# A change to a kernel

A Trainium2 kernel in raw Bass for eight cores. Each change is traced through the code before it is run; then its result is given, and at the end why.

## The inputs

The reference program's inputs, by name, type and shape, before any split over the cores:

~~~text
x: float32 [32, 256, 256]
cond_1024: float32 [32, 256]
L0_cond_router_w: float32 [8, 256]
L0_cond_router_t_w: float32 [8, 256]
L0_cond_router_bias: float32 [8]
L0_cond_sw1: float32 [512, 256]
L0_cond_sw3: float32 [512, 256]
L0_cond_sw2: float32 [256, 512]
L0_cond_rw1: float32 [8, 128, 256]
L0_cond_rw2: float32 [8, 256, 128]
L1_cond_Wx: float32 [256, 256]
L1_cond_Wh: float32 [256, 256]
L1_cond_b: float32 [256]
~~~

## The kernel

This version passes the check below. Parts that the changes do not touch are left out, as marked.

~~~python
from contextlib import ExitStack
import concourse.bass as bass
from concourse import mybir
F32 = mybir.dt.float32
F32R = mybir.dt.float32r
F16 = mybir.dt.float16
ALU = mybir.AluOpType
ACT = mybir.ActivationFunctionType
AX = mybir.AxisListType
P = 128
CORES = 8
BATCH, TIME, DIM = 32, 256, 256
SEQS = BATCH // CORES
EXPERTS = 8
HIDDEN_SHARED = 512
KT = DIM // P
STEPS = 64
CHUNKS = TIME // STEPS
TOK = STEPS * SEQS
SHARED = HIDDEN_SHARED // P
BLOCKS = SHARED + EXPERTS
TILES = 2 * SHARED + EXPERTS
EPS = 1e-9
Z_SCALE = 2.0 ** 8
COND = 0
RW = COND + KT * SEQS
RT = RW + KT * EXPERTS
RB = RT + KT * EXPERTS
RANK = RB + EXPERTS
EYE = RANK + EXPERTS
WH = EYE + P
S_COLS = WH + KT * DIM
ROUTE_TILES = [(0, TOK // P), (TOK // P, CHUNKS * TOK // P)]
LATER_TILES = ROUTE_TILES[1][1] - ROUTE_TILES[1][0]
LOGIT_CHUNKS = [(0, 1), (1, 3), (3, 4)]
LOGIT_OPS, ROUTER_OPS = 2, 25
UP_BANKS = 3
UNITS = ("T0 T1 T2 T3 T4 T5 D0 T6 T7 D1 T8 D2 T9 D3 T10 T11 D4 T12 D5 T13 D6 T14 D7 T15 "
         "D8 D9 D10 D11").split()
UNIT_COLS = KT * P
UNIT_MMS = 6
CHUNK_MMS = len(UNITS) * UNIT_MMS
WX = len(UNITS) * UNIT_COLS
W_COLS = WX + KT * DIM
EDGES = [0, 1, *range(2, W_COLS // UNIT_COLS + 1, 2)]
PIECES = [(a * UNIT_COLS, b * UNIT_COLS) for a, b in zip(EDGES, EDGES[1:])]
X_AFTER = 5
LOW_ROW = 32
BIAS_MMS = KT
INPUT_MMS = BIAS_MMS * 3 * KT
INPUT_LAG = 3
AHEAD, BEHIND = 2, 4
WARM_UPS = 9
# ... lines 54 to 71 left out
RATE, INPUT_RATE = 3, 2
MORE_STEPS = 8
BLOCK_STEPS, INPUT_STEPS, IDLE_STEPS = plan()
def work_tables(c):
    pe, act, dve = {}, {}, {}
    tile_step = {}
    for mm, t in enumerate(BLOCK_STEPS[c]):
        unit, n = UNITS[mm // UNIT_MMS], mm % UNIT_MMS
        pe.setdefault(t, []).append((unit[0], int(unit[1:]), n))
        if unit[0] == "T" and n == UNIT_MMS - 1:
            tile_step[int(unit[1:])] = t
    made = []
    for b in range(BLOCKS):
        if b < SHARED:
# ... lines 86 to 88 left out
            made.append(max(gate + 3, value + 1))
        else:
            tile = tile_step[b + SHARED]
            act.setdefault(tile + 1, []).append(("squash", b))
            made.append(tile + 2)
        dve.setdefault(made[b], []).append(("product", b))
    for b in range(BLOCKS):
        split = made[b] + (2 if made[b] + 1 in act else 1)
        act.setdefault(split, []).append(("high", b))
        dve.setdefault(split + 1, []).append(("low", b))
# ... lines 99 to 103 left out
    for n, t in enumerate(INPUT_STEPS[c]):
        pe.setdefault(t, []).append(("I", n, 0))
    return pe, act, dve
PE_WORK, ACT_WORK, DVE_WORK = zip(*([{}] * 3 if c == 0 else work_tables(c) for c in range(CHUNKS)))
FIRST_PE = (
# ... lines 109 to 112 left out
FIRST_ACT = (
    "x0 w0 router w1 w2 w3 w4 squash0 copy_logits0 x1 w5 x2 squash1 scores0 high0 w6 x3 squash2 high1 "
    "copy_logits1 w7 w8 w9 squash3 copy_logits2 high2 w10 w11 high3 w12 scores1 squash4 squash5 w13 w14 "
    "squash6 bias high4 high5 squash7 w15 wh high6 high7 squash8 high8 squash9 high9 squash10 squash11 "
    "high10 high11 residual_high0 residual_high1"
).split()
FIRST_DVE = (
# ... lines 120 to 122 left out
    "first_route11 first_route12 first_route13 first_route14 half_silu3 first_route15 product3 "
    "first_route16 low2 first_route17 first_route18 later_route0 first_route19 later_route1 first_route20 "
    "low3 first_route21 first_route22 later_route2 first_route23 later_route3 first_route24 later_route4 "
    "later_route5 split_gates later_route6 later_route7 later_route8 later_route9 product4 product5 "
    "later_route10 bias low4 low5 product6 product7 low_w15 low6 low7 product8 wh later_route11 low8 "
    "product9 later_route12 later_route13 later_route14 low9 product10 later_route15 later_route16 "
    "product11 low10 later_route17 low11 later_route18 later_route19 later_route20 later_route21 "
    "later_route22 residual0 residual1 later_route23 residual_low0 later_route24 residual_low1 copy_gates"
).split()
FIRST_POOL = (
    "low_w2 low_w3 low_w5 low_w6 low_w7 low_w8 low_w9 low_w10 low_w11 low_w12 low_w13 low_w14"
).split()
def parted(step):
    what = step.rstrip("0123456789")
    return what, int(step[len(what):] or 0)
OUT_SLOTS = (4, 8)
LATE_STEPS = 8
EARLY_SLOTS = (STEPS - LATE_STEPS + 2, STEPS - LATE_STEPS + 4)
def moe_rnn(nc, x_in, w_in, s_in, b_in, scratch, out):
    with ExitStack() as ctx:
        def sb(name, shape, dt=F32):
            return ctx.enter_context(nc.sbuf_tensor(name, shape, dt))
        def pb(name, shape):
            return ctx.enter_context(nc.psum_tensor(name, shape, F32))
        def sem(name):
            return ctx.enter_context(nc.semaphore(name))
        probe = sb("probe", [P, 1])
        w_raw = sb("w_raw", [P, W_COLS])
        w_hi = sb("w_hi", [P, W_COLS], F32R)
        w_lo = sb("w_lo", [P, W_COLS], F32R)
        small = sb("small", [P, S_COLS])
        x = sb("x", [P, CHUNKS, KT, TOK])
        x_hi = sb("x_hi", [P, CHUNKS, KT, TOK], F32R)
        x_lo = sb("x_lo", [P, CHUNKS, KT, TOK], F32R)
        x1 = [sb(f"x1_{p}", [P, KT, TOK]) for p in range(2)]
        x1_hi = sb("x1_hi", [P, KT, TOK], F32R)
        x1_lo = sb("x1_lo", [P, KT, TOK], F32R)
        gate_bc = [sb(f"gate_bc{p}", [P, TOK // P, EXPERTS, P]) for p in range(2)]
        g = [sb(f"g{i}", [P, TOK]) for i in range(BLOCKS)]
        u = [sb(f"u{i}", [P, TOK]) for i in range(2)]
        hs = [sb(f"hs{i}", [P, TOK]) for i in range(4)]
        hs_hi = [sb(f"hs_hi{i}", [P, TOK], F32R) for i in range(6)]
        hs_lo = [sb(f"hs_lo{i}", [P, TOK], F32R) for i in range(6)]
        cond_t = sb("cond_t", [P, KT, P])
        cond_s = sb("cond_s", [P, KT * SEQS])
        wh_hi = sb("wh_hi", [P, KT * DIM], F16)
        wh_lo = sb("wh_lo", [P, KT * DIM], F16)
        state_parts = [sb(f"state_parts{i}", [P, KT, 2 * SEQS], F16) for i in range(4)]
        h = [sb(f"h{p}", [P, KT, TOK]) for p in range(2)]
        b_raw = sb("b_raw", [LOW_ROW + 1, DIM])
        b_parts = sb("b_parts", [P, DIM], F32R)
        ones = sb("ones", [P, TOK], F32R)
        rw_pad = sb("rw_pad", [P, KT, P], F32R)
        t_bias = sb("t_bias", [P, EXPERTS])
        route_sb = sb("route_sb", [2 * EXPERTS, CHUNKS * TOK])
        comb_t = sb("comb_t", [LATER_TILES * EXPERTS, P])
        per_token = {n: sb(n, [P, CHUNKS * TOK // P, EXPERTS])
                     for n in ("logit", "score", "sel", "hit", "first", "second", "comb")}
        per_tile = {n: sb(n, [P, CHUNKS * TOK // P]) for n in ("top", "den", "inv", "big")}
        gate_twice = sb("gate_twice", [P, TOK // P, LOW_ROW + EXPERTS])
        gate_parts = sb("gate_parts", [LOW_ROW + EXPERTS, TOK], F32R)
        pick = sb("pick", [LOW_ROW + EXPERTS, EXPERTS], F32R)
        rec = [pb(f"rec{p}", [P, 512]) for p in range(2)]
        spare = [pb(f"spare{i}", [P, 512]) for i in range(2)]
        up = [pb(f"up{i}", [P, 512]) for i in range(UP_BANKS)]
        acc = pb("acc", [P, KT, TOK])
        logit_banks = [rec[0], spare[0], rec[1]]
        turned = spare[1]
        first_gates, later_gates = rec[0], spare[0]
        spread = [bank_[:, n * TOK:(n + 1) * TOK] for bank_ in (rec[0], *spare, rec[1])
                  for n in range(2)]
        probe_set = sem("probe_set")
        small_loaded = sem("small_loaded")
        wh_loaded = sem("wh_loaded")
        b_loaded = sem("b_loaded")
        x_loaded = [sem(f"x_loaded{c}") for c in range(CHUNKS)]
        w_loaded = [sem(f"w_loaded{i}") for i in range(len(PIECES))]
        comb_stored = sem("comb_stored")
        picks_made = sem("picks_made")
        picks_cleared = sem("picks_cleared")
        gate_twice_cleared = sem("gate_twice_cleared")
        gate_hi_done = sem("gate_hi_done")
        gate_lo_done = sem("gate_lo_done")
        gate_spread = sem("gate_spread")
        gate_loaded = [sem(f"gate_loaded{c}") for c in range(CHUNKS)]
# ... lines 208 to 240 left out
        ones_set = sem("ones_set")
        b_hi_done = sem("b_hi_done")
        b_lo_done = sem("b_lo_done")
        first_high_done = sem("first_high_done")
        z_done = sem("z_done")
        h_hi_done = sem("h_hi_done")
        h_done = sem("h_done")
        h_lo_done = sem("h_lo_done")
        out_done = sem("out_done")
        block = ctx.enter_context(nc.Block())
        def z(t, m=None, steps=1):
            bank, at = rec[(t // STEPS) % 2], (t % STEPS) * SEQS
            if m is not None:
                return bank[:, m * TOK + at:m * TOK + at + steps * SEQS]
            return bank[:, 0:KT * TOK].rearrange("p (m n) -> p m n", m=KT)[:, :, at:at + SEQS]
        def state_columns(t):
            return slice((t % STEPS) * SEQS, (t % STEPS + 1) * SEQS)
        def high_part(t):
            return state_parts[(t - 1) % 4][:, :, SEQS:2 * SEQS]
        def low_part(t):
            return state_parts[t % 4][:, :, 0:SEQS]
        def up_bank(c, tile):
            return up[(c * TILES + tile) % UP_BANKS][:, 0:TOK]
        def weight_piece(col):
            return next(i for i, (a, b) in enumerate(PIECES) if a <= col < b)
        @block.sync
        def _(sp):
            sp.dma_start(x[:, 0], x_in[:, 0]).then_inc(x_loaded[0], 16)
            for n, (a, b) in enumerate(PIECES):
                sp.dma_start(w_raw[:, a:b], w_in[:, a:b]).then_inc(w_loaded[n], 16)
                if X_AFTER <= n + 1 < X_AFTER + CHUNKS - 1:
                    c = n + 2 - X_AFTER
                    sp.dma_start(x[:, c], x_in[:, c]).then_inc(x_loaded[c], 16)
            sp.dma_start(small[:, WH:], s_in[:, WH:]).then_inc(wh_loaded, 16)
            sp.wait_ge(b_cleared, 2)
            for row in (0, LOW_ROW):
                sp.dma_start(b_raw[row:row + 1, :], b_in).then_inc(b_loaded, 16)
            def gates_out():
                sp.wait_ge(comb_copied, 1)
                sp.dma_start(scratch[:, :], comb_t[:, :]).then_inc(comb_stored, 16)
                sp.wait_ge(comb_stored, 16)
            def gates_in(c):
                rows = scratch[(c - 1) * 2 * EXPERTS:c * 2 * EXPERTS, :].rearrange("(o r) n -> o (r n)", o=1)
                sp.dma_start(gate_bc[c % 2][:, :, :, :].rearrange("p s e n -> p (s e n)"),
                             rows.broadcast_to([P, EXPERTS * TOK])).then_inc(gate_loaded[c], 16)
            def store(c, k, cols):
                sp.dma_start(out[:, c, k, cols], x1[c % 2][:, k, cols]).then_inc(out_stored, 16)
            gates_out()
            gates_in(1)
            gates_in(2)
            for c in range(CHUNKS - 1):
                if 1 <= c and c + 2 < CHUNKS:
                    sp.wait_ge(hs_done, (c + 1) * BLOCKS)
                    gates_in(c + 2)
                for k in range(KT):
                    sp.wait_ge(out_done, c * KT + k + 1)
                    store(c, k, slice(0, TOK))
            late = TOK - LATE_STEPS * SEQS
            for k in range(KT):
                sp.wait_ge(out_done, (CHUNKS - 1) * KT + k + 1)
                store(CHUNKS - 1, k, slice(0, late))
            sp.wait_ge(out_done, CHUNKS * KT + 1)
            store(CHUNKS - 1, slice(0, KT), slice(late, TOK))
            sp.wait_ge(out_stored, 16 * (KT * CHUNKS + 1))
        @block.tensor
        def _(pe):
            def mm(dst, w, v, start=False, stop=False):
                return pe.matmul(dst, w, v, start=start, stop=stop, skip_group_check=True)
            def time_bias():
                pe.wait_ge(cond_tiled, 1)
                for k in range(KT):
                    ins = mm(turned[:, 0:EXPERTS], cond_t[:, k, :],
                             small[:, RT + k * EXPERTS:RT + (k + 1) * EXPERTS], k == 0, k == KT - 1)
                ins.then_inc(t_bias_done, 1)
            def logits(n):
                a, b = LOGIT_CHUNKS[n]
                pe.wait_ge(rw_lo_done, 1)
                pe.wait_ge(x_lo_done, b)
                dst = logit_banks[n][:, 0:(b - a) * TOK].rearrange("p (c n) -> p c n", c=b - a)
                for part in (x_hi, x_lo):
                    for k in range(KT):
                        ins = mm(dst, rw_pad[:, k, :], part[:, a:b, k, :], part is x_hi and k == 0,
                                 part is x_lo and k == KT - 1)
                ins.then_inc(route_done, 1)
            def turn_logits(i):
                pe.wait_ge(t_bias_copied, 1)
                if i == 0:
                    pe.wait_ge(route_copied, 1)
                else:
                    pe.wait_ge(route_copied, len(LOGIT_CHUNKS))
                    pe.wait_ge(router_step[0], LOGIT_OPS)
                for n in range(*ROUTE_TILES[i]):
                    ins = pe.transpose(turned[:, n * 2 * EXPERTS:(n + 1) * 2 * EXPERTS],
                                       route_sb[:, n * P:(n + 1) * P],
                                       small[0:2 * EXPERTS, EYE:EYE + 2 * EXPERTS])
                ins.then_inc(turned_done, 1)
            def turn_gates(i):
# ... lines 338 to 340 left out
                if i == 0:
                    for n in range(a, b):
                        ins = pe.transpose(first_gates[0:LOW_ROW + EXPERTS, n * P:(n + 1) * P], gate_twice[:, n, :],
                                           small[:, EYE:EYE + P])
                else:
                    pe.wait_ge(hs_done, BLOCKS)
                    ins = pe.transpose(later_gates[0:LATER_TILES * EXPERTS, 0:P],
                                       comb[:, a:b, :].rearrange("p t e -> p (t e)"), small[:, EYE:EYE + P])
                ins.then_inc(comb_turned[i], 1)
            def spread_gates(n):
# ... lines 351 to 359 left out
                for e in (2 * n, 2 * n + 1):
                    rows = pick[:, e:e + 1].broadcast_to([LOW_ROW + EXPERTS, P])
                    ins = mm(spread[e], rows, gate_parts[:, :], e % 2 == 0, True)
                ins.then_inc(gate_spread, 1)
            def weights_ready(col):
                pe.wait_ge(w_lo_done[weight_piece(col)], 1)
            def parts_ready(part, half, col):
                if half == 0 and part == 0:
                    pe.wait_ge(w_hi_done, weight_piece(col) + 1)
                if half == 0 and part == 2:
                    weights_ready(col)
            def up_wait(c, i):
                back, prev = divmod(c * TILES + i - UP_BANKS, TILES)
                if back >= 0:
                    if prev >= 2 * SHARED:
                        pe.wait_ge(act_done, back * BLOCKS + prev - SHARED + 1)
                    elif prev % 2:
                        pe.wait_ge(hs_done, back * BLOCKS + prev // 2 + 1)
                    else:
                        pe.wait_ge(u_done, back * SHARED + prev // 2 + 1)
# ... lines 380 to 393 left out
            def down_mm(c, b, n):
                part, m = divmod(n, KT)
                col = UNITS.index(f"D{b}") * UNIT_COLS + m * P
                if n == 0:
                    pe.wait_ge(hs_hi_done, c * BLOCKS + b + 1)
                    if b == 0 and c > 0:
                        pe.wait_ge(x1_done, c * KT)
                if part == 2 and m == 0:
                    pe.wait_ge(hs_lo_done, c * BLOCKS + b + 1)
                if c == 0 and n == 0:
                    weights_ready(col)
                w = w_lo if part == 1 else w_hi
                v = hs_lo[b % 6] if part == 2 else hs_hi[b % 6]
                ins = mm(acc[:, m, :], w[:, col:col + P], v[:, :], b == 0 and n == 0, b == BLOCKS - 1 and part == 2)
                if n == UNIT_MMS - 1:
                    ins.then_inc(block_done, 1)
            def bias_mm(c, m):
                if c == 0 and m == 0:
                    pe.wait_ge(ones_set, 1)
                    pe.wait_ge(b_lo_done, 1)
                    pe.wait_ge(hs_done, BLOCKS)
                mm(rec[c % 2][:, m * TOK:(m + 1) * TOK], b_parts[:, m * P:(m + 1) * P], ones[:, :], m == 0)
            def input_mm(c, n):
                k, part, m = n // (3 * KT), n // KT % 3, n % KT
                col = WX + k * DIM + m * P
                if part == 0 and m == 0:
                    if c == 0:
                        weights_ready(col)
                    pe.wait_ge(x1_hi_done, c * KT + k + 1)
                if part == 2 and m == 0:
                    pe.wait_ge(x1_lo_done, c * KT + k + 1)
                w = w_lo if part == 1 else w_hi
                v = x1_lo if part == 2 else x1_hi
                ins = mm(rec[c % 2][:, m * TOK:(m + 1) * TOK], w[:, col:col + P], v[:, k, :])
                if n == INPUT_MMS - 1:
                    ins.then_inc(input_done, 1)
            def moe(c, t):
                for what, i, n in PE_WORK[c].get(t, ()):
                    if what == "T":
                        up_mm(c, i, n)
                    if what == "D":
                        down_mm(c, i, n)
                    if what == "I" and i < BIAS_MMS:
                        bias_mm(c, i)
                    elif what == "I":
                        input_mm(c, i - BIAS_MMS)
            def wh(part, k, m):
                return part[:, k * DIM + m * P:k * DIM + (m + 1) * P]
            def start_state():
                pe.wait_ge(wh_loaded, 16)
                pe.wait_ge(cond_scaled, 1)
                for m in range(KT):
                    for k in range(KT):
                        mm(z(0, m), small[:, WH + k * DIM + m * P:WH + k * DIM + (m + 1) * P],
                           cond_s[:, k * SEQS:(k + 1) * SEQS])
            def weights_low(t):
                if t + 2 < TIME:
                    pe.wait_ge(h_hi_done, t + 2)
                else:
                    pe.wait_ge(h_done, t + 1)
                for m in range(KT):
                    for k in range(KT):
                        mm(z(t + 1, m), wh(wh_lo, k, m), high_part(t)[:, k, :])
            def weights_high(t):
                pe.wait_ge(h_lo_done, t + 1)
                if (t + 2) % STEPS:
                    for m in range(KT):
                        for k in range(KT):
                            ins = mm(z(t + 1, m, 2), wh(wh_hi, k, m), state_parts[t % 4][:, k, :])
                else:
                    for m in range(KT):
                        for k in range(KT):
                            ins = mm(z(t + 1, m), wh(wh_hi, k, m), low_part(t)[:, k, :])
                ins.then_inc(z_done, 1)
                if (t + 2) % STEPS == 0 and t + 2 < TIME:
                    first_high(t + 1)
            def first_high(t):
                for m in range(KT):
                    for k in range(KT):
                        ins = mm(z(t + 1, m), wh(wh_hi, k, m), high_part(t)[:, k, :])
                ins.then_inc(first_high_done, 1)
            pe.wait_ge(ones_set, 1)
            for _ in range(WARM_UPS):
                mm(acc[:, :, :], ones[:, 0:P],
                   ones[:, :].rearrange("p (o n) -> p o n", o=1).broadcast_to([P, KT, TOK]), True)
            for what, n in map(parted, FIRST_PE):
                if what == "time_bias":
# ... lines 481 to 498 left out
                    start_state()
                if what == "inputs":
                    for mm_ in range(INPUT_MMS):
                        input_mm(0, mm_)
            moe(1, -2)
            pe.wait_ge(wh_lo_done, 1)
            pe.wait_ge(h_done, 1)
            first_high(0)
            moe(1, -1)
            for t in range(TIME - 1):
                weights_low(t)
                weights_high(t)
                for c in range(1, CHUNKS):
                    moe(c, t)
                for _ in range(IDLE_STEPS.count(t)):
                    mm(spare[0][:, 0:TOK], ones[:, 0:P], ones[:, :], True)
        @block.scalar
        def _(act):
            def split_w(n):
                a, b = PIECES[n]
                act.wait_ge(w_loaded[n], 16)
                if a < WX:
                    act.copy(w_hi[:, a:b], w_raw[:, a:b]).then_inc(w_hi_done, 1)
                else:
                    act.activation(w_hi[:, a:b], w_raw[:, a:b], ACT.Copy, scale=Z_SCALE).then_inc(w_hi_done, 1)
            def split_wh():
                act.wait_ge(wh_loaded, 16)
                act.activation(wh_hi[:, :], small[:, WH:WH + KT * DIM], ACT.Copy, scale=Z_SCALE).then_inc(wh_hi_done, 1)
            def split_x(c):
                act.wait_ge(x_loaded[c], 16)
                act.copy(x_hi[:, c], x[:, c]).then_inc(x_hi_done, 1)
            def split_router():
                act.wait_ge(rw_cleared, 1)
                act.wait_ge(small_loaded, 16)
                act.copy(rw_pad[:, :, 0:EXPERTS], small[:, RW:RW + KT * EXPERTS].rearrange("p (k e) -> p k e", k=KT)
                         ).then_inc(rw_hi_done, 1)
            def split_bias():
                act.wait_ge(b_cleared, 2)
                act.wait_ge(b_loaded, 32)
                act.activation(b_parts[0:LOW_ROW + 1, :], b_raw[:, :], ACT.Copy, scale=Z_SCALE).then_inc(b_hi_done, 1)
            def copy_logits(n):
                act.wait_ge(route_done, n + 1)
                a, b = (c * TOK for c in LOGIT_CHUNKS[n])
                act.copy(route_sb[:, a:b], logit_banks[n][0:2 * EXPERTS, 0:b - a]).then_inc(route_copied, 1)
            def scores(i):
                a, b = ROUTE_TILES[i]
                act.wait_ge(router_step[i], LOGIT_OPS)
                act.activation(per_token["score"][:, a:b, :], per_token["logit"][:, a:b, :], ACT.Sigmoid
                               ).then_inc(score_done, 1)
            def squash(c, b):
                tile = 2 * b if b < SHARED else b + SHARED
                act.wait_ge(up_done, c * TILES + tile + 1)
                if c > 0:
                    act.wait_ge(hs_done, (c - 1) * BLOCKS + b + 1)
                if b < SHARED:
                    ins = act.activation(g[b][:, :], up_bank(c, tile), ACT.Tanh, scale=0.5)
                else:
                    ins = act.activation(g[b][:, :], up_bank(c, tile), ACT.Gelu)
                ins.then_inc(act_done, 1)
            def high(c, b):
                act.wait_ge(hs_done, c * BLOCKS + b + 1)
                if c * BLOCKS + b >= 6:
                    act.wait_ge(block_done, c * BLOCKS + b - 5)
                act.copy(hs_hi[b % 6][:, :], hs[b % 4][:, :]).then_inc(hs_hi_done, 1)
            def high_x1(c, k):
                act.wait_ge(x1_done, c * KT + k + 1)
                if c > 0:
                    act.wait_ge(input_done, c)
                act.copy(x1_hi[:, k, :], x1[c % 2][:, k, :]).then_inc(x1_hi_done, 1)
            def moe(c, t):
                for what, b in ACT_WORK[c].get(t, ()):
                    if what == "squash":
                        squash(c, b)
                    if what == "high":
                        high(c, b)
                    if what == "high_x1":
                        high_x1(c, b)
            def state_high(t):
                if t == 1 or t % STEPS == 0 and t > 0:
                    act.wait_ge(first_high_done, t // STEPS + 1)
                act.activation(high_part(t), z(t), ACT.Tanh, scale=1.0 / Z_SCALE).then_inc(h_hi_done, 1)
            def state(t):
                if t > 0:
                    act.wait_ge(z_done, t)
                c = t // STEPS
                if t % STEPS == 0 and c >= 2:
                    act.wait_ge(out_done, (c - 1) * KT)
                act.activation(h[c % 2][:, :, state_columns(t)], z(t), ACT.Tanh, scale=1.0 / Z_SCALE
                               ).then_inc(h_done, 1)
            act.dma_start(small[:, 0:WH], s_in[:, 0:WH]).then_inc(small_loaded, 16)
            act.wait_ge(probe_set, 1)
            act.activation(probe[:, :], probe[:, :], ACT.Sigmoid)
            for what, n in map(parted, FIRST_ACT):
                if what == "router":
                    split_router()
                if what == "x":
                    split_x(n)
                if what == "w":
                    split_w(n)
                if what == "wh":
                    split_wh()
                if what == "bias":
                    split_bias()
                if what == "copy_logits":
                    copy_logits(n)
                if what == "scores":
                    scores(n)
                if what == "squash":
                    squash(0, n)
                if what == "high":
                    high(0, n)
                if what == "residual_high":
                    high_x1(0, n)
            act.wait_ge(input_done, 1)
            state_high(0)
            state(0)
            state_high(1)
            moe(1, -1)
            for t in range(TIME - 1):
                state(t + 1)
                if t + 2 < TIME - 1:
                    state_high(t + 2)
                for c in range(1, CHUNKS):
                    moe(c, t)
        @block.gpsimd
        def _(pool):
            pool.memset(probe[:, :], 0.0).then_inc(probe_set, 1)
            pool.memset(ones[:, :].bitcast(F32), 1.0).then_inc(ones_set, 1)
            pool.memset(rw_pad[:, :, :].bitcast(F32), 0.0).then_inc(rw_cleared, 1)
            pool.memset(b_parts[:, :].bitcast(F32), 0.0).then_inc(b_cleared, 1)
            pool.memset(b_raw[:, :], 0.0).then_inc(b_cleared, 1)
            pool.memset(pick[:, :].bitcast(F32), 0.0).then_inc(picks_cleared, 1)
            pool.memset(gate_twice[:, :, :], 0.0).then_inc(gate_twice_cleared, 1)
            def low_w(n):
                a, b = PIECES[n]
                pool.wait_ge(w_hi_done, n + 1)
                pool.tensor_tensor(w_lo[:, a:b], w_raw[:, a:b], w_hi[:, a:b].bitcast(F32), ALU.subtract
                                   ).then_inc(w_lo_done[n], 1)
            pool.wait_ge(small_loaded, 16)
            pool.tensor_copy(cond_t[:, :, :].rearrange("p k (t b) -> p k t b", b=SEQS),
                             small[:, COND:COND + KT * SEQS].rearrange("p (k o b) -> p k o b", k=KT, o=1)
                             .broadcast_to([P, KT, P // SEQS, SEQS])).then_inc(cond_tiled, 1)
            for _, n in map(parted, FIRST_POOL):
                low_w(n)
        @block.vector
        def _(dve):
            def low_w(n):
                a, b = PIECES[n]
                dve.wait_ge(w_hi_done, n + 1)
                if a < WX:
                    ins = dve.tensor_tensor(w_lo[:, a:b], w_raw[:, a:b], w_hi[:, a:b].bitcast(F32), ALU.subtract)
                else:
                    ins = dve.scalar_tensor_tensor(out=w_lo[:, a:b], in0=w_raw[:, a:b], scalar=Z_SCALE,
                                                   in1=w_hi[:, a:b].bitcast(F32), op0=ALU.mult, op1=ALU.subtract)
                ins.then_inc(w_lo_done[n], 1)
            def low_wh():
                dve.wait_ge(wh_hi_done, 1)
                dve.scalar_tensor_tensor(out=wh_lo[:, :], in0=small[:, WH:WH + KT * DIM], scalar=Z_SCALE,
                                         in1=wh_hi[:, :], op0=ALU.mult, op1=ALU.subtract).then_inc(wh_lo_done, 1)
            def low_x(c):
                dve.wait_ge(x_hi_done, c + 1)
                dve.tensor_tensor(x_lo[:, c], x[:, c], x_hi[:, c].bitcast(F32), ALU.subtract).then_inc(x_lo_done, 1)
            def each(v):
                p, n = v.shape
                return v.rearrange("p (t o) -> p t o", o=1).broadcast_to([p, n, EXPERTS])
            def per_expert(v, tiles):
                return v.rearrange("p (o e) -> p o e", o=1).broadcast_to([P, tiles, EXPERTS])
            def routing(i, op):
                a, b = ROUTE_TILES[i]
                n, done = b - a, router_step[i]
                v = {k: t[:, a:b, :] for k, t in per_token.items()} | {k: t[:, a:b] for k, t in per_tile.items()}
                parts = turned[:, a * 2 * EXPERTS:b * 2 * EXPERTS].rearrange("p (t e) -> p t e", t=n)
                bias, rank = (per_expert(small[:, at:at + EXPERTS], n) for at in (RB, RANK))
                if op == 0:
                    dve.wait_ge(turned_done, i + 1)
                elif op == LOGIT_OPS:
                    dve.wait_ge(score_done, i + 1)
                else:
                    dve.wait_ge(done, op)
                if op == 0:
# ... lines 679 to 723 left out
            def split_gates():
                dve.wait_ge(comb_turned[0], 1)
                dve.tensor_copy(gate_parts[:, :], first_gates[0:LOW_ROW + EXPERTS, 0:TOK]).then_inc(gate_hi_done, 1)
                dve.wait_ge(gate_hi_done, 1)
                low = slice(LOW_ROW, LOW_ROW + EXPERTS)
                dve.tensor_tensor(gate_parts[low, :], first_gates[low, 0:TOK], gate_parts[low, :].bitcast(F32),
                                  ALU.subtract).then_inc(gate_lo_done, 1)
            def copy_gates():
                dve.wait_ge(comb_turned[1], 1)
                dve.tensor_copy(comb_t[:, :], later_gates[0:LATER_TILES * EXPERTS, 0:P]).then_inc(comb_copied, 1)
            def low_router():
                dve.wait_ge(rw_hi_done, 1)
                dve.tensor_tensor(rw_pad[:, :, EXPERTS:2 * EXPERTS],
                                  small[:, RW:RW + KT * EXPERTS].rearrange("p (k e) -> p k e", k=KT),
                                  rw_pad[:, :, 0:EXPERTS].bitcast(F32), ALU.subtract).then_inc(rw_lo_done, 1)
            def make_picks():
                dve.wait_ge(small_loaded, 16)
                dve.wait_ge(picks_cleared, 1)
                for row in (0, LOW_ROW):
                    rows = slice(row, row + EXPERTS)
                    dve.tensor_copy(pick[rows, :], small[rows, EYE + row:EYE + row + EXPERTS]).then_inc(picks_made, 1)
            def scale_condition():
                dve.wait_ge(small_loaded, 16)
                dve.tensor_scalar(cond_s[:, :], small[:, COND:COND + KT * SEQS], Z_SCALE, None, ALU.mult
                                  ).then_inc(cond_scaled, 1)
            def copy_time_bias():
                dve.wait_ge(t_bias_done, 1)
                dve.tensor_copy(t_bias[:, :], turned[:, 0:EXPERTS]).then_inc(t_bias_copied, 1)
            def low_bias():
                dve.wait_ge(b_hi_done, 1)
                rows = slice(LOW_ROW, LOW_ROW + 1)
                dve.scalar_tensor_tensor(out=b_parts[rows, :], in0=b_raw[rows, :], scalar=Z_SCALE,
                                         in1=b_parts[rows, :].bitcast(F32), op0=ALU.mult, op1=ALU.subtract
                                         ).then_inc(b_lo_done, 1)
            def half_silu(c, j):
                dve.wait_ge(act_done, c * BLOCKS + j + 1)
                if j >= 2:
                    dve.wait_ge(hs_done, c * BLOCKS + j - 1)
                dve.scalar_tensor_tensor(out=u[j % 2][:, :], in0=g[j][:, :], scalar=1.0, in1=up_bank(c, 2 * j),
                                         op0=ALU.add, op1=ALU.mult).then_inc(u_done, 1)
            def product(c, b):
                if c * BLOCKS + b >= 4:
                    dve.wait_ge(hs_lo_done, c * BLOCKS + b - 3)
                if b < SHARED:
                    dve.wait_ge(u_done, c * SHARED + b + 1)
                    dve.wait_ge(up_done, c * TILES + 2 * b + 2)
                    dve.scalar_tensor_tensor(out=hs[b % 4][:, :], in0=u[b % 2][:, :], scalar=0.5,
                                             in1=up_bank(c, 2 * b + 1), op0=ALU.mult, op1=ALU.mult).then_inc(hs_done, 1)
                else:
                    e = b - SHARED
                    if c == 0:
# ... lines 775 to 778 left out
                    halves = [v[:, :].rearrange("p (s n) -> p s n", s=2) for v in (hs[b % 4], g[b])]
                    gates = spread[e].rearrange("p (s n) -> p s n", s=2) if c == 0 else gate_bc[c % 2][:, :, e, :]
                    dve.tensor_tensor(halves[0], halves[1], gates, ALU.mult).then_inc(hs_done, 1)
            def low(c, b):
                dve.wait_ge(hs_hi_done, c * BLOCKS + b + 1)
                if c * BLOCKS + b >= 6:
                    dve.wait_ge(block_done, c * BLOCKS + b - 5)
                dve.tensor_tensor(hs_lo[b % 6][:, :], hs[b % 4][:, :], hs_hi[b % 6][:, :].bitcast(F32), ALU.subtract
                                  ).then_inc(hs_lo_done, 1)
            def residual(c, m):
                if m == 0:
                    dve.wait_ge(block_done, (c + 1) * BLOCKS)
                    if c >= 2:
                        dve.wait_ge(out_stored, 16 * KT * (c - 1))
                dve.scalar_tensor_tensor(out=x1[c % 2][:, m, :], in0=acc[:, m, :], scalar=1.0 / 3.0, in1=x[:, c, m, :],
                                         op0=ALU.mult, op1=ALU.add).then_inc(x1_done, 1)
            def low_x1(c, k):
                dve.wait_ge(x1_hi_done, c * KT + k + 1)
                if c > 0:
                    dve.wait_ge(input_done, c)
                dve.tensor_tensor(x1_lo[:, k, :], x1[c % 2][:, k, :], x1_hi[:, k, :].bitcast(F32), ALU.subtract
                                  ).then_inc(x1_lo_done, 1)
            def moe(c, t):
                for what, b in DVE_WORK[c].get(t, ()):
                    if what == "half_silu":
                        half_silu(c, b)
                    if what == "product":
                        product(c, b)
                    if what == "low":
                        low(c, b)
                    if what == "residual":
                        residual(c, b)
                    if what == "low_x1":
                        low_x1(c, b)
            def add_states(c, ks, a, b):
                dve.wait_ge(h_done, c * STEPS + b)
                cols = slice(a * SEQS, b * SEQS)
                dve.tensor_tensor(x1[c % 2][:, ks, cols], x1[c % 2][:, ks, cols], h[c % 2][:, ks, cols], ALU.add
                                  ).then_inc(out_done, 1)
            def state_low(t):
                dve.wait_ge(h_done, t + 1)
                dve.tensor_tensor(low_part(t), h[(t // STEPS) % 2][:, :, state_columns(t)], high_part(t),
                                  ALU.subtract).then_inc(h_lo_done, 1)
            for what, n in map(parted, FIRST_DVE):
                if what == "pick":
                    make_picks()
                if what == "cond":
                    scale_condition()
                if what == "router":
                    low_router()
                if what == "time_bias":
                    copy_time_bias()
                if what == "bias":
                    low_bias()
                if what == "wh":
                    low_wh()
                if what == "low_x":
                    low_x(n)
                if what == "low_w":
                    low_w(n)
                if what in ("first_route", "later_route"):
                    routing(0 if what == "first_route" else 1, n)
                if what == "split_gates":
                    split_gates()
                if what == "copy_gates":
                    copy_gates()
                if what == "half_silu":
                    half_silu(0, n)
                if what == "product":
                    product(0, n)
                if what == "low":
                    low(0, n)
                if what == "residual":
                    residual(0, n)
                if what == "residual_low":
                    low_x1(0, n)
            state_low(0)
            for t in range(TIME - 1):
                c, s = divmod(t, STEPS)
                if t + 1 < TIME - 1:
                    state_low(t + 1)
                for n in range(1, CHUNKS):
                    moe(n, t)
                if c > 0 and s in OUT_SLOTS:
                    k = OUT_SLOTS.index(s)
                    add_states(c - 1, slice(k, k + 1), 0, STEPS)
                if c == CHUNKS - 1 and s in EARLY_SLOTS:
                    k = EARLY_SLOTS.index(s)
                    add_states(c, slice(k, k + 1), 0, STEPS - LATE_STEPS)
            add_states(CHUNKS - 1, slice(0, KT), STEPS - LATE_STEPS, STEPS)
def kernel(x, cond_1024, L0_cond_router_w, L0_cond_router_t_w, L0_cond_router_bias, L0_cond_sw1,
           L0_cond_sw3, L0_cond_sw2, L0_cond_rw1, L0_cond_rw2, L1_cond_Wx, L1_cond_Wh, L1_cond_b):
    import numpy as np
    import concourse.bacc as bacc
    from concourse.bass_utils import run_bass_kernel_spmd
    def rows(a):
        a = np.asarray(a).reshape(KT, P, -1)
        return a.transpose(1, 0, 2).reshape(P, -1)
    def cols(a):
        return rows(np.asarray(a).T)
    x_np = np.asarray(x).reshape(CORES, SEQS, CHUNKS, STEPS, KT, P).transpose(0, 5, 2, 4, 3, 1)
    x_np = np.ascontiguousarray(x_np).reshape(CORES, P, CHUNKS, KT, TOK)
    w1, w3, wx = cols(L0_cond_sw1), cols(L0_cond_sw3), rows(L1_cond_Wx)
    sw2, rw1, rw2 = np.asarray(L0_cond_sw2), np.asarray(L0_cond_rw1), np.asarray(L0_cond_rw2)
    def unit(name):
        i = int(name[1:])
        if name[0] == "T" and i < 2 * SHARED:
            return (w3 if i % 2 else w1).reshape(P, KT, SHARED, P)[:, :, i // 2].reshape(P, UNIT_COLS)
        if name[0] == "T":
            return rw1[i - 2 * SHARED].reshape(P, KT, P).transpose(2, 1, 0).reshape(P, UNIT_COLS)
        if i < SHARED:
            return sw2[:, i * P:(i + 1) * P].T
        return rw2[i - SHARED].T
    w_np = np.ascontiguousarray(np.concatenate([unit(name) for name in UNITS] + [wx], axis=1))
    bias = np.broadcast_to(np.asarray(L0_cond_router_bias)[None, :], (P, EXPERTS))
    rank = np.broadcast_to(np.arange(EXPERTS, 0, -1, dtype=np.float32)[None, :], (P, EXPERTS))
    eye = np.eye(P, dtype=np.float32)
    b_np = np.asarray(L1_cond_b).reshape(1, DIM)
    maps = []
    for n in range(CORES):
        cond = np.asarray(cond_1024)[n * SEQS:(n + 1) * SEQS]
        s_np = np.concatenate([cols(cond), cols(L0_cond_router_w), cols(L0_cond_router_t_w), bias, rank, eye,
                               rows(L1_cond_Wh)], axis=1)
        maps.append({"x_in": x_np[n], "w_in": w_np, "s_in": np.ascontiguousarray(s_np), "b_in": b_np})
    nc = bacc.Bacc("TRN2", target_bir_lowering=False, num_devices=CORES)
    ins = [nc.dram_tensor(n, a.shape, F32, kind="ExternalInput").ap() for n, a in maps[0].items()]
    scratch = nc.dram_tensor("scratch", (LATER_TILES * EXPERTS, P), F32, kind="Internal").ap()
    out = nc.dram_tensor("out", (P, CHUNKS, KT, TOK), F32, kind="ExternalOutput").ap()
    moe_rnn(nc, *ins, scratch, out)
    results = run_bass_kernel_spmd(nc, maps, core_ids=list(range(CORES))).results
    got = np.stack([np.asarray(r["out"]) for r in results])
    got = got.reshape(CORES, P, CHUNKS, KT, STEPS, SEQS).transpose(0, 5, 2, 4, 3, 1)
    return np.ascontiguousarray(got).reshape(BATCH, TIME, DIM)
~~~

## The check

Each version is built for the chip and then run in the instruction-level simulator with its race detector on. The run must end, and the outputs must be finite and agree with the reference within bounds. A version can fail by a data race, a semaphore race, a deadlock, NaN or inf, wrong values, a read of memory that it has not written, or a refusal by the build. The simulator fills memory that was never written with NaN and refuses most reads of bytes that still belong to an earlier tile.

## Change 1, to the kernel above

~~~diff
--- before.py
+++ after.py
@@ -455,11 +455,15 @@
                     for k in range(KT):
                         mm(z(t + 1, m), wh(wh_lo, k, m), high_part(t)[:, k, :])
             def weights_high(t):
-                pe.wait_ge(h_lo_done, t + 1)
                 if (t + 2) % STEPS:
+                    mm(z(t + 2, 0), wh(wh_hi, 0, 0), high_part(t+1)[:, 0, :])
+                    pe.wait_ge(h_lo_done, t + 1)
                     for m in range(KT):
                         for k in range(KT):
-                            ins = mm(z(t + 1, m, 2), wh(wh_hi, k, m), state_parts[t % 4][:, k, :])
+                            if m==0 and k==0:
+                                ins = mm(z(t + 1, 0), wh(wh_hi, 0, 0), low_part(t)[:, 0, :])
+                            else:
+                                ins = mm(z(t + 1, m, 2), wh(wh_hi, k, m), state_parts[t % 4][:, k, :])
                 else:
                     for m in range(KT):
                         for k in range(KT):
~~~

### Trace

1. The diff has one hunk, in `weights_high(t)`, and it changes three things.
   - (a) `pe.wait_ge(h_lo_done, t + 1)` leaves the head of the function and now stands inside the `if (t + 2) % STEPS:` branch.
   - (b) A new matmul before that wait writes `z(t + 2, 0)` in a `rec` bank from `wh_hi` and `high_part(t+1)[:, 0, :]`.
   - (c) In the loop, m=0,k=0 now writes only `z(t + 1, 0)` from `low_part(t)[:, 0, :]`; the other three pairs keep the two-step form.
   - The context after the hunk matters too: the `else:` branch reads `low_part(t)`.

2. (a) Does the else branch lose its wait? The removed line served both branches, and the added one is only in the if branch. The else branch runs when (t+2)%64 = 0: t = 62, 126, 190, 254. Its text is `mm(z(t + 1, m), wh(wh_hi, k, m), low_part(t)[:, k, :])`, and no wait precedes it in `weights_high`.

3. Do other waits cover it? At t=62, `weights_low(62)` does `pe.wait_ge(h_hi_done, 64)`, met by `state_high(63)` on ScalarE. `low_part(62)` is `state_parts[62 % 4][:, :, 0:4]` = `state_parts[2]`, written by VectorE in `state_low(62)`, which waits `h_done` ≥ 63 and `high_part(62)`, then increments `h_lo_done` to 63. ScalarE's `state_high(63)` does not wait for VectorE: the ScalarE order is `state(62)`, `state_high(63)`, with waits only on `z_done`, and on `first_high_done` at boundaries. So h_hi_done = 64 says nothing about `state_low(62)`.

4. Could an earlier PE wait imply it? At t=61, (63)%64 ≠ 0, so the if branch waits `h_lo_done` ≥ 62, meaning `state_low(61)`. That is one short of 63. The `moe(c, 61)` matmuls may wait on `hs_lo_done`, `x1_done` and similar VectorE semaphores. In the VectorE loop, iteration 61 issues `state_low(62)` and then `moe(n, 61)`, so only a wait for work issued after `state_low(62)` would cover it. PE's `moe(c, 61)` comes before `weights_low(62)`. The plan that fixes those steps is left out, so t=62 alone is not claimed on that ground; t=254 is examined next.

5. At t=254 `weights_low(254)` takes `pe.wait_ge(h_done, 255)`, met by `state(254)` on ScalarE. `state_low(254)` on VectorE waits for that same value before it subtracts, writing `state_parts[254 % 4]` = `state_parts[2]`. PE therefore starts its four `wh_lo` matmuls while VectorE starts `state_low(254)`, then reads `low_part(254)` at once. VectorE's iteration 253 puts `state_low(254)` ahead of other work, and nothing that PE waits for follows it: the last chunk's outputs feed only `out_done` and the store. At t=253 PE waited `h_lo_done` ≥ 254, which is `state_low(253)`. The write and the read have no order between them. Engines synchronise only through semaphores, as the Trainium skill's big-picture page states, so this is a read-after-write race.

6. What would the unordered read return? `state_parts[2]` low columns hold `low_part(250)` if VectorE is late, a finite value of the same tiny scale. So no NaN comes of it at t=254, and the numeric error would be small. The detector is what meets it.

7. (b) Is the early matmul ordered? `high_part(t+1)` is `state_parts[t % 4][:, :, 4:8]`, written by `state_high(t+1)`, whose increment is number t+2. `weights_low(t)` waited exactly t+2 whenever t+2 < 256, and the last if-branch trip is t=253, with `state_high(254)` the 255th increment. That read is closed.

8. Does the early write meet ScalarE in the bank? z(t+2) and z(t+1) share a bank when (t+2)%64 ≠ 0. `state(t)` and `state_high(t+1)` precede the increment in ScalarE's strict FIFO, and `state(t+1)` waits `z_done` ≥ t+1, raised by the last matmul of `weights_high(t)`. No ScalarE read overlaps.

9. (c) Is the sum intact? For t=0 the old m=0,k=0 matmul added Wh·low(0) to z(1) and Wh·high(1) to z(2). The new pair adds the same two terms once each, without `start`. `ins` ends at m=1,k=1, so `z_done` still rises once after every term. The f16 operands are unchanged in kind. This closes.

10. The if branch is sound. The else branch reads `low_part(t)` at t=62, 126, 190 and 254 with its own wait gone, and at t=254 nothing printed replaces it on any schedule. The forecast is a data race on `state_parts[2]` between VectorE's `state_low` and PE's matmul, probably first at t=62, ahead of any difference in values.

Verdict before the run: it fails with a data race (chance of passing: 4 in 100).

### Result

The version failed with a data race.

~~~text
RaceCondition: Single-core race (core 0)
READ(state_parts2) without proper synchronization with prior op WRITE(state_parts2) which is DVE instruction #198, but this READ is only synchronized with DVE instructions through #196.
Prior Instruction I-5797 : DVE TensorTensor wait:S[h_done]>=63 out=[dt.float16@state_parts2_set:[[16, 128], [8, 2], [1, 4]]] in=[dt.float32@h0_set+248:[[512, 128], [256, 2], [1, 4]], dt.float16@state_parts1_set+4:[[16, 128], [8, 2], [1, 4]]] op=AluOpType.subtract  update:S[h_lo_done]++1
Current Instruction I-1388 :  PE Matmult out=[dt.float32@rec0_set+252:[[512, 128], [1, 4]]] in=[dt.float16@state_parts2_set:[[16, 128], [1, 4]], dt.float16@wh_hi_set:[[512, 128], [1, 128]]] start_tensor_calc=False stop_tensor_calc=False tile_size=(128, 128) tile_position=(0, 0) 
~~~

## Why change 1 failed

Another version passed the same check. Against the failing version (the hunks that bear on the fault; 10 others are left out):

~~~diff
--- before.py
+++ after.py
@@ -455,15 +456,11 @@
                     for k in range(KT):
                         mm(z(t + 1, m), wh(wh_lo, k, m), high_part(t)[:, k, :])
             def weights_high(t):
+                pe.wait_ge(h_lo_done, t + 1)
                 if (t + 2) % STEPS:
-                    mm(z(t + 2, 0), wh(wh_hi, 0, 0), high_part(t+1)[:, 0, :])
-                    pe.wait_ge(h_lo_done, t + 1)
                     for m in range(KT):
                         for k in range(KT):
-                            if m==0 and k==0:
-                                ins = mm(z(t + 1, 0), wh(wh_hi, 0, 0), low_part(t)[:, 0, :])
-                            else:
-                                ins = mm(z(t + 1, m, 2), wh(wh_hi, k, m), state_parts[t % 4][:, k, :])
+                            ins = mm(z(t + 1, m, 2), wh(wh_hi, k, m), state_parts[t % 4][:, k, :])
                 else:
                     for m in range(KT):
                         for k in range(KT):
~~~

The message fixes the pair. Its write waits `S[h_done]>=63`, so it is `state_low(62)`, writing `low_part(62)` = `state_parts[2][:, :, 0:4]`. Its read goes to `rec0` column 252 = 63·4, which is `z(63)`, so t = 62. There (62 + 2) % 64 = 0, so `weights_high(62)` takes the `else:` branch and reads `low_part(t)[:, k, :]`.

In the passing kernel `pe.wait_ge(h_lo_done, t + 1)` at the head served both branches. The change put it inside the `if` only, so at t = 62 nothing demands `h_lo_done` ≥ 63. `weights_low(62)` waits `h_hi_done` ≥ 64, an increment of ScalarE, which does not wait for `state_low(62)`. Hence the message: the write is DVE #198, and the PE read is ordered only through #196.

In the repair, the `weights_high` hunk puts the wait back at the head and drops the early matmul. That cures the race rather than silencing the check.

The rule comes from the Trainium skill's architecture page: engines run in parallel and synchronise only through semaphores, and unsynchronised access to the same memory is a real hazard. On a chip the matmul may therefore take the older `low_part(58)`, giving a wrong low correction; not run.

The trace in hindsight. Steps 2 and 3 decided it: the wait left the `else:` branch, and ScalarE's count does not carry VectorE's write.

Step 3 has two false phrases. "waits `h_done` ≥ 63 and `high_part(62)`": the only wait printed is `h_done`; ScalarE's order covers the high part. "waits only on `z_done`, and on `first_high_done` at boundaries": `state` also waits `out_done` at t = 128 and 192. Neither touches t = 62.

The message settles the doubt of step 4: no `moe` wait covered t = 62. The race at t = 254 was not run. Step 5's claim that nothing PE waits for follows `state_low(254)` rests partly on the left-out plan. Steps 7 to 9, on the early matmul, hold when recounted, but the run stopped before testing them fully.

To carry over. When a wait that stood before an `if`/`else` is moved into one arm, check each read in the other arm for a wait on the same producer, working out which loop trips take that arm.
